# A change to a kernel

A Trainium2 kernel in raw Bass. Each change is traced through the code before it is run; then its result is given, and at the end why.

## The inputs

The reference program's inputs, by name, type and shape:

~~~text
x: float32 [8, 128, 128]
ctx_1024: float32 [8, 128, 128]
mask_Bx1xSxS2_if1: int32 [8, 1, 128, 128]
mask_BxSx1_ff1: float32 [8, 128, 1]
L0_xattn_Wv: float32 [128, 128]
L0_xattn_bv: float32 [128]
L0_xattn_Wk: float32 [128, 128]
L0_xattn_bk: float32 [128]
L0_xattn_Wq: float32 [128, 128]
L0_xattn_bq: float32 [128]
L0_xattn_Wo: float32 [128, 128]
L0_xattn_bo: float32 [128]
L0_xattn_rel_emb: float32 [128, 128]
L0_ffn_clip_x: float32 [1]
L0_ffn_clip_down: float32 [1]
L0_ffn_w_gate: float32 [352, 128]
L0_ffn_w_up: float32 [352, 128]
L0_ffn_w_down: float32 [128, 352]
L1_xattn_wq_w: float32 [128, 128]
L1_xattn_wq_b: float32 [128]
L1_xattn_wk_w: float32 [128, 128]
L1_xattn_wk_b: float32 [128]
L1_xattn_wv_w: float32 [128, 128]
L1_xattn_wv_b: float32 [128]
L1_xattn_wo_w: float32 [128, 128]
L1_xattn_wo_b: float32 [128]
L1_ffn_wqkv: float32 [2, 128, 1536]
L1_ffn_q_scale: float32 [2, 64]
L1_ffn_k_scale: float32 [2, 64]
L1_ffn_wo: float32 [2, 512, 128]
L1_ffn_ln_g: float32 [2, 128]
L1_ffn_ln_b: float32 [2, 128]
L1_ffn_w1: float32 [2, 128, 682]
L1_ffn_b1: float32 [2, 682]
L1_ffn_w2: float32 [2, 341, 128]
L1_ffn_b2: float32 [2, 128]
~~~

## The kernel

This version passes the check below. Parts that the changes do not touch are left out, as marked.

~~~python
from contextlib import ExitStack
import numpy as np
import concourse.bass as bass
from concourse import mybir
F32 = mybir.dt.float32
BF16 = mybir.dt.bfloat16
I32 = mybir.dt.int32
ALU = mybir.AluOpType
ACT = mybir.ActivationFunctionType
AX = mybir.AxisListType
P = 128
NB = 8
T = NB * P
H, D = 16, 8
G, HG = 2, 8
# ... lines 16 to 20 left out
QC = 8
NCH = P // QC
# ... lines 23 to 27 left out
QMAX = 127.0
SOFT = 1.0 / float(np.sqrt(np.float32(D)))
C_IDENT, C_SHIFT, C_BAND, C_ROWMASK, C_ROT, C_END = 0, 128, 256, 384, 392, 392 + 256
A_WQ, A_WK, A_WV, A_WO, A_BV, A_BO, A_BQK, A_REL, A_AM, A_END = 0, 256, 512, 640, 768, 896, 1024, 1028, 1028 + 512, 1548
B_WQ, B_WK, B_WV, B_WO, B_BV, B_BO, B_BQK, B_END = 0, 128, 256, 384, 512, 640, 768, 770
Q_WG, Q_WU, Q_WD, Q_CLIP, Q_END = 0, 384, 768, 1120, 1122
F_QKV, F_WO, F_W1, F_W2, F_B1, F_B2, F_LN, F_SC, F_END = 0, 1536, 2048, 2730, 3114, 3120, 3248, 3250, 3250 + 128
def cross_attention_pack(wq, wk, wv, wo, bq, bk, bv, bo, rel=None, am=None):
    twice = lambda w: np.stack([w.reshape(P, G, 64)] * 2, 2).reshape(P, 256)
    col = lambda b: np.concatenate([b.reshape(G, 64).T] * 2, 0)
    row = lambda b: np.broadcast_to(b, (P, P))
    parts = [twice(wq), twice(wk), wv, wo, row(bv), row(bo), col(bq), col(bk)]
    if rel is not None:
        at = np.clip(np.clip(np.arange(256) - 127, -64, 64) + 64, 0, 127)
        ext = rel[at].T.reshape(G, 64, 256)
        parts += [np.concatenate([ext[g], ext[g]], 0) for g in range(G)] + [am]
# ... lines 44 to 47 left out
def constants():
# ... lines 49 to 53 left out
    c[:, C_ROWMASK:C_ROWMASK + HG] = (np.arange(P)[:, None] % 64) // D == np.arange(HG)[None]
# ... lines 55 to 62 left out
    sign = np.concatenate([-np.ones(32), np.ones(32)]).astype(np.float32)
# ... lines 64 to 66 left out
def build(nc, x_d, ctxT_d, maskT_d, const_d, l0_d, ffn0_d, l1_d, f_d, out_d):
    with ExitStack() as stack:
# ... lines 69 to 71 left out
        def sem(name):
            if name not in sems:
                sems[name] = stack.enter_context(nc.semaphore(name))
            return sems[name]
        X = sb("X", [NB, P])
        zv = sb("zv", [D + 1 + 2 * NB * H * (D + 1)])
        Y = sb("Y", [NB, P])
        ctxT = sb("ctxT", [T])
# ... lines 80 to 84 left out
        ident = const[:, C_IDENT:C_IDENT + P]
# ... lines 86 to 89 left out
        st3 = sb("st3", [3, G, T], BF16)
        stU, stW, stX = (st3[:, k, :, :] for k in range(3))
        rel3 = sb("rel3", [3, G, 256], BF16)
        relU, relW, relX = (rel3[:, k, :, :] for k in range(3))
        blk = sb("blk", [3, HG, NB, P], BF16)
        part = sb("part", [2, T], BF16)
        blk16 = blk[:, :, :, :, :].rearrange("p a b c d -> p (a b c d)")
        RSIZE = RING * 2 * NB * QC * HG
        ring = blk16[:, 0:RSIZE].rearrange("p (r b n q h) -> p r b n q h", r=RING, b=2, n=NB, q=QC)
        part1 = blk16[:, RSIZE:RSIZE + 2 * T].rearrange("p (b t) -> p b t", b=2)
        full = sb("full", [2 * G, T])
        rest = sb("rest", [T])
        St = sb("St", [2, 512])
        PT = sb("PT", [HG * NB * P])
# ... lines 104 to 108 left out
        rec = sb("rec", [NB, HG])
# ... lines 110 to 116 left out
        w_x1 = rest[:, 0:B_END]
        V1 = st3[:, :, :, :].rearrange("p k g t -> p (k g t)").bitcast(F32)[:, 0:NB * H * (D + 1)]\
            .rearrange("p (n h d) -> p n h d", n=NB, h=H)
        less_magic = sb("less_magic", [1])
        ymax = sb("ymax", [2])
        ones = sb("ones", [P])
# ... lines 123 to 131 left out
        sig = sb("sig", [2])
        pmax = sb("pmax", [2])
        gmax = sb("gmax", [2])
        asc = sb("asc", [2])
# ... lines 136 to 138 left out
        m1 = sb("m1", [2, HG])
# ... lines 140 to 155 left out
        ps = stack.enter_context(nc.psum_tensor("ps", [P, 8, 512], F32))
# ... lines 157 to 164 left out
        P1 = view(big, 2048, 2, T)
        HG_ = view(big, 4096, 3, T)
        gelu = view(big, 7168, 4, 256)
        blkf = blk[:, :, :, :, :].rearrange("p a b c d -> p (a b c d)").bitcast(F32)
        OA = full[:, 3, :].rearrange("p (j c) -> p j c", j=2)
        OU = full[:, 3, 0:512].rearrange("p (j c) -> p j c", j=2)
        PA = (view(blkf, 4096, HG, NB, P), view(big, 0, HG, NB, P))
        VPAD = view(blkf, 0, D + 1 + 2 * NB * H * (D + 1))
        kblk = view(blkf, 4096, HG, NB, P)
        R = view(blkf, 0, 2, T)
        SQ = view(blkf, 4096, T)
        T2 = view(blkf, 5120, T)
        QT = view(blkf, 6144, 2, 4, P)
        KT = view(blkf, 7168, 2, 4, P)
        VL = view(blkf, 9216, 3, LH, LD + 1)
        LO = view(blkf, 10776, 2, 512)
        LOT = full[:, 0, 0:512].rearrange("p (a b) -> p a b", a=4)
        hT = full[:, 1, :].rearrange("p (n t) -> p n t", n=NB)
        block = stack.enter_context(nc.Block())
        @block.sync
        def _(sp):
            sp.dma_start(X[:, :, :], x_d).then_inc(sem("x_in"), 16)
            sp.dma_start(ctxT[:, :], ctxT_d).then_inc(sem("ctx_in"), 16)
            sp.dma_start(w_x[:, :], l0_d).then_inc(sem("l0_in"), 16)
            sp.dma_start(const[:, :], const_d).then_inc(sem("const_in"), 16)
            sp.dma_start(maskT, maskT_d).then_inc(sem("mask_in"), 16)
            sp.dma_start(w_f0[:, :], ffn0_d).then_inc(sem("ffn0_in"), 16)
            sp.dma_start(w_f[:, 0, :], f_d[0]).then_inc(sem("f_in"), 16)
            sp.dma_start(w_f[:, 1, :], f_d[1]).then_inc(sem("f_in"), 16)
            sp.wait_ge(sem("st_set"), 3)
            sp.dma_start(w_x1, l1_d).then_inc(sem("l1_in"), 16)
            for done, lo, hi in ((2, 0, 4), (3, 4, 6), (4, 6, 8)):
                sp.wait_ge(sem("result"), done)
                sp.dma_start(out_d[:, lo:hi, :], Z[:, lo:hi, :]).then_inc(sem("stored"), 16)
            sp.wait_ge(sem("stored"), 48)
        @block.tensor
        def _(pe):
            mm, tr = nc.tensor.matmul, nc.tensor.transpose
            def add(out, l, r, start=False):
                return mm(out, l, r, start=start, stop=False, skip_group_check=True)
            def transpose_norm(k):
                for n in range(NB):
                    pe.wait_ge(sem("y"), NB * k + n + 1)
                    i = tr(ps[:, 6 + n // 4, (n % 4) * P:(n % 4 + 1) * P], Y[:, n, :], ident)
                    if n % 4 == 3:
                        i.then_inc(sem("yT_ps"), 1)
            def project(wx, w, src, g, which):
                for c in range(2):
# ... lines 213 to 221 stand in the diff
                pe.wait_ge(sem("o_norm"), 3 + h)
                pe.wait_ge(sem("proj"), 5)
                for n in range(4 * h, 4 * h + 4):
                    i = tr(ps[:, h, (n % 4) * P:(n % 4 + 1) * P], O[:, n, :], ident)
                i.then_inc(sem("oT_ps"), 1)
            def project_first_o(h):
                pe.wait_ge(sem("oT"), 1 + h)
                for n in range(4 * h, 4 * h + 4):
                    i = mm(ps[:, 2 + h, (n % 4) * P:(n % 4 + 1) * P], OT[:, n, :], w_x[:, A_WO:A_WO + P],
                           start=(n % 4 == 0), stop=True, skip_group_check=True)
                i.then_inc(sem("wo_ps"), 1)
            def turn_second_o(h):
                pe.wait_ge(sem("o_norm"), 8 + 4 * h)
                if h == 1:
                    pe.wait_ge(sem("zT"), 1)
                for n in range(4 * h, 4 * h + 4):
                    i = tr(ps[:, 7, (n % 4) * P:(n % 4 + 1) * P], O[:, n, :], ident)
                i.then_inc(sem("oT_ps"), 1)
            def project_second_o(h):
                pe.wait_ge(sem("oT"), 3 + h)
                for n in range(4 * h, 4 * h + 4):
                    i = mm(ps[:, 7, (n % 4) * P:(n % 4 + 1) * P], OT[:, n, :], w_x1[:, B_WO:B_WO + P],
                           start=(n % 4 == 0), stop=True, skip_group_check=True)
                i.then_inc(sem("wo_ps"), 1)
            pe.wait_ge(sem("ctx_in"), 16)
            pe.wait_ge(sem("l0_in"), 16)
            project(w_x, A_WK, ctxT, 0, 0)
            pe.wait_ge(sem("const_in"), 16)
            transpose_norm(0)
            pe.wait_ge(sem("yT"), 2)
            project(w_x, A_WQ, YT, 0, 1)
            project(w_x, A_WK, ctxT, 1, 2)
            pe.wait_ge(sem("proj"), 2)
            pe.wait_ge(sem("query_rest"), 1)
            project(w_x, A_WQ, YT, 1, 1)
            values(0)
            def score_chunk(c):
                g, q = c // NCH, (c % NCH) * QC
                if c >= 4:
                    pe.wait_ge(sem("expd"), c - 3)
                if c == 0:
                    pe.wait_ge(sem("st_set"), 2)
                    pe.wait_ge(sem("lower"), 2)
                elif c == 2:
                    pe.wait_ge(sem("proj"), 4)
                elif c == NCH:
                    pe.wait_ge(sem("st_set"), 3)
                pe.wait_ge(sem("ring"), c + 1)
                bank = ps[:, c % 4, :].rearrange("p (n q h) -> p n q h", q=QC, n=NB)
                add(bank, ident_b[:, :], pen_b[:, :, q:q + QC].rearrange("p n (q o) -> p n q o", o=1)
                    .to_broadcast([P, NB, QC, HG]), start=True)
# ... lines 273 to 277 left out
                    for rl, b in ((relU, 0), (relW, 0), (relX, 1)):
                        last = add(bank[:, :, i, :], rl[:, g, off:off + P], ring[:, c % RING, b, :, i, :])
                last.then_inc(sem("scores"), 1)
            def turn_chunk(c):
                pe.wait_ge(sem("st_copied"), c + 1)
                if c == 0:
                    pe.wait_ge(sem("proj"), 3)
                if c >= 2:
                    pe.wait_ge(sem("chunk_max"), c - 1)
                for j in range(4):
                    i = tr(turned_b[:, c % 2, P * j:P * (j + 1)], St_b[:, c % 2, P * j:P * (j + 1)], ident_b[:, :])
                i.then_inc(sem("turned"), 1)
            def shift_chunk(c):
                pe.wait_ge(sem("chunk_max"), c + 1)
                for j in range(4):
                    i = add(ps[:, c % 4, P * j:P * (j + 1)],
                            mneg[:, c % 2, j:j + 1].to_broadcast([P, P]), negid_b[:, :])
                i.then_inc(sem("shifted"), 1)
            def weigh_values(g, n):
                if n == 0:
                    pe.wait_ge(sem("expd"), NCH * (g + 1))
                if n == 0 and g == 0:
                    pe.wait_ge(sem("v"), 1)
                    pe.wait_ge(sem("value_ones"), 1)
                if n % 4 == 0 and g == 1:
                    pe.wait_ge(sem("o_norm"), n // 4 + 1)
                for h in range(HG):
                    r = 32 * (h // 2)
                    at = (D + 1) * (1 + 2 * (H * n + HG * g + h) - h % 2)
                    i = mm(ps[r:r + 2 * (D + 1), 6 + n // 4, P * (n % 4):P * (n % 4 + 1)], VP0[:, at:at + 2 * (D + 1)],
                           PA[g][:, h, n, :], start=(n % 4 == 0 and h % 2 == 0), stop=True, skip_group_check=True)
                if n % 4 == 3:
                    i.then_inc(sem("o_ps"), 1)
            def turn_outputs_back(g, c):
                pe.wait_ge(sem("oa_taken"), 2 * g + c + 1)
                for k in range(4):
                    i = tr(ps[:, 6 + c, P * k:P * (k + 1)], OA[:, c, P * k:P * (k + 1)], ident)
                i.then_inc(sem("oa_back"), 1)
            pe.wait_ge(sem("consts_b"), 1)
            pe.wait_ge(sem("penalties"), 1)
            for c in range(G * NCH + 2):
                if c < G * NCH:
                    score_chunk(c)
                if 1 <= c <= G * NCH:
                    turn_chunk(c - 1)
                if c >= 2:
                    shift_chunk(c - 2)
                if 18 <= c < 26:
# ... lines 326 to 345 stand in the diff
                    i = tr(ps[:, 4, 192 * m + 64 * t:192 * m + 64 * t + r // 2].bitcast(BF16),
                           wq_i[0:r, m, t, :], ident_b[0:r, 0:r])
            i.then_inc(sem("wqT_ps"), 1)
            pe.wait_ge(sem("wq"), 7)
            for t, r in enumerate(FT0):
                tr(ps[0:r, 5, 64 * t:64 * (t + 1)].bitcast(BF16),
                   wd_i[:, P * t:P * t + r], ident_b[:, :])
# ... lines 353 to 369 stand in the diff
                    pe.wait_ge(sem("xq"), c + 1)
                if u >= 2:
                    pe.wait_ge(sem("hid"), u - 1)
                for m in range(2):
                    i = mm(ps[0:r, 2 * (u % 2) + m, :], wqT[:, m, P * t:P * t + r],
                           xq[:, 512 * c:512 * (c + 1)], start=True, stop=True)
                i.then_inc(sem("gateup"), 1)
            spread_max(1)
            unread(9, 0)
            for n in range(NB):
                if n % 4 == 0:
                    if n == 4:
                        unread(2, 0)
                    pe.wait_ge(sem("hq"), 3 * (n // 4 + 1))
                for t, r in enumerate(FT0):
                    i = mm(ps[:, 6 + n // 4, (n % 4) * P:(n % 4 + 1) * P], hq[0:r, t, P * n:P * (n + 1)],
                           wdT[0:r, t, :], start=(n % 4 == 0 and t == 0), stop=(t == 2), skip_group_check=True)
                if n % 4 == 3:
                    i.then_inc(sem("down_ps"), 1)
            def queries1(h):
                for n in range(4 * h, 4 * h + 4):
                    pe.wait_ge(sem("y"), 2 * NB + n + 1)
                    i = tr(ps[:, 6 + h, (n % 4) * P:(n % 4 + 1) * P], Y[:, n, :], ident)
                i.then_inc(sem("yT_ps"), 1)
                if h == 0:
                    unread(3, 0)
                pe.wait_ge(sem("yT"), 5 + h)
                mm(ps[:, 4 + h, :], w_x1[:, B_WQ:B_WQ + P], YT[:, 512 * h:512 * (h + 1)], start=True, stop=True)\
                    .then_inc(sem("proj_ps"), 1)
            def scores1(n, c):
                if n == 0:
                    pe.wait_ge(sem("proj"), 6)
                    pe.wait_ge(sem("key_blocks"), 1)
                else:
                    pe.wait_ge(sem("less_max"), 2 * n - 1 + c)
                if n == 4:
                    pe.wait_ge(sem("proj"), 7)
                for g in range(G):
                    r = 64 * g
                    i = mm(ps[:, 2 * c + g, :].rearrange("p (h k) -> p h k", h=4),
                           full[r:r + 64, 2, P * n:P * (n + 1)], kblk[r:r + 64, 4 * c:4 * c + 4, n, :],
                           start=True, stop=True)
                i.then_inc(sem("scores1"), 1)
            def turn1(u):
                pe.wait_ge(sem("exp1"), u + 1)
                if u == 0:
                    pe.wait_ge(sem("proj"), 7)
                for c in range(2):
                    if u >= 1:
                        pe.wait_ge(sem("pt1"), 2 * (u - 1) + c + 1)
                    for j in range(4):
                        i = tr(ps[:, 4 + c, P * j:P * (j + 1)], S1[:, u % 2, P * (4 * c + j):P * (4 * c + j + 1)], ident)
                    i.then_inc(sem("turned1"), 1)
            def weigh1(u):
# ... lines 424 to 426 left out
                for h in range(HG):
                    g, r = h // 4, 32 * (h % 4)
                    at = (D + 1) * (1 + 2 * (H * n + HG * g + 4 * c + h % 4) - g)
                    if h % 4 == 0:
                        pe.wait_ge(sem("pt1"), 2 * u + h // 4 + 1)
                    i = mm(ps[r:r + 2 * (D + 1), 6, P * c:P * (c + 1)], VPAD[:, at:at + 2 * (D + 1)],
# ... lines 433 to 435 left out
            def turn_back(n):
# ... lines 437 to 443 left out
                for k in range(G):
                    i = tr(ps[:, 7, P * k:P * (k + 1)], OU[:, n % 2, P * k:P * (k + 1)], ident)
                i.then_inc(sem("o_back"), 1)
            def turn_first_z():
                pe.wait_ge(sem("o_norm"), 9)
                for n in range(4):
                    pe.wait_ge(sem("z_in"), n + 1)
                    i = tr(ps[:, 7, n * P:(n + 1) * P], Z[:, n, :], ident)
                i.then_inc(sem("zT_ps"), 1)
            def turn_second_z():
                pe.wait_ge(sem("lexp"), 2)
                for n in range(4, NB):
                    pe.wait_ge(sem("z_in"), n + 1)
                    i = tr(ps[:, 4, (n % 4) * P:(n % 4 + 1) * P], Z[:, n, :], ident)
                i.then_inc(sem("zT_ps"), 1)
            def turn_next_z(i, q):
# ... lines 460 to 462 left out
                for n in range(2):
                    t = tr(ps[:, 4, P * n:P * (n + 1)], Z[:, 2 * j + n, :], ident)
                t.then_inc(sem("zT_ps"), 1)
            hidden_done = [0]
            def qkv(i, lo=0, hi=3):
                l, n = divmod(i, NB)
                pe.wait_ge(sem("zT"), n // 4 + 1 if l == 0 else 3 + n // 2)
                if i == 0:
                    pe.wait_ge(sem("less_max"), G * NB - 1 if hi == 2 else G * NB)
# ... lines 472 to 476 left out
                for c in range(lo, hi):
                    m = mm(ps[:, c, :], hT[:, n, :], w_f[:, l, F_QKV + 512 * c:F_QKV + 512 * (c + 1)], start=True, stop=True)
                    if c >= 1:
                        m.then_inc(sem("qk_ps") if c == 1 else sem("v_tile_ps"), 1)
            def turn_qk(i):
# ... lines 482 to 488 left out
                for c in range(2):
                    for j in range(4):
                        t = tr(ps[:, 5 + c, P * j:P * (j + 1)], R[:, i % 2, P * (4 * c + j):P * (4 * c + j + 1)], ident)
                t.then_inc(sem("qkT_ps"), 1)
            def score(i):
# ... lines 494 to 496 left out
                for c in range(2):
                    add(ps[:, 3 + c, :], ident_b[:, :],
                        band_b[:, :].rearrange("p (o k) -> p o k", o=1).to_broadcast([P, 4, P]), start=True)
# ... lines 500 to 503 left out
            def shift(i):
                pe.wait_ge(sem("lmax"), i + 1)
                for c in range(2):
                    m = add(ps[:, 3 + c, :], ident_b[:, :],
                            lneg[:, i % 2, 4 * c:4 * c + 4].rearrange("p (h o) -> p h o", o=1).to_broadcast([P, 4, P]))
                m.then_inc(sem("lshifted"), 1)
            def turn_o(i):
# ... lines 511 to 515 left out
                for j in range(4):
                    t = tr(ps[:, 7, P * j:P * (j + 1)], LO[:, i % 2, P * j:P * (j + 1)], ident)
                t.then_inc(sem("loT_ps"), 1)
            def project_o(i):
                pe.wait_ge(sem("loT"), i + 1)
                for j in range(4):
                    m = mm(ps[:, 7, 0:P], LOT[:, j, :], w_f[:, i // NB, F_WO + P * j:F_WO + P * (j + 1)],
                           start=(j == 0), stop=(j == 3))
                m.then_inc(sem("lwo_ps"), 1)
            def turn_p(i):
# ... lines 526 to 528 left out
                for c in range(2):
                    for j in range(4):
                        t = tr(ps[:, 5 + c, P * j:P * (j + 1)], S1[:, i % 2, P * (4 * c + j):P * (4 * c + j + 1)], ident)
                    t.then_inc(sem("pT_ps"), 1)
            def weigh(i):
                pe.wait_ge(sem("qkv_read"), i + 1)
                for h in range(LH):
# ... lines 536 to 538 left out
                    m = mm(ps[:, 5 + h // 4, 65 * (h % 4):65 * (h % 4 + 1)], P1[:, i % 2, P * h:P * (h + 1)],
                           VL[:, i % 3, s, :], start=(h % 4 == 0), stop=True, skip_group_check=True)
                m.then_inc(sem("lo_ps"), 1)
            def shift_tokens(i, q):
# ... lines 543 to 547 left out
                mm(ps[:, 3, 0:P].rearrange("p (n e) -> p n e", n=2), const[:, C_SHIFT:C_SHIFT + P],
                   Z[:, 2 * j:2 * j + 2, 64:128], start=True, stop=True).then_inc(sem("shift_ps"), 1)
            def turn_norm(i, q):
                j = q % 4
                pe.wait_ge(sem("lexp"), min(i + 1, 2 * NB))
                for n in range(2):
                    pe.wait_ge(sem("y"), 3 * NB + 2 * q + n + 1)
                    t = tr(ps[:, 3, P * n:P * (n + 1)], Y[:, 2 * j + n, :], ident)
                t.then_inc(sem("yT_ps"), 1)
            def hidden(i, q):
# ... lines 558 to 564 left out
                for t, r in enumerate(FT1):
                    for m in range(2):
                        x = mm(ps[0:r, t, 256 * m:256 * (m + 1)], w_f[:, l, F_W1 + HID * m + P * t:F_W1 + HID * m + P * t + r],
                               YT[:, 256 * j:256 * (j + 1)], start=(m == 0), stop=True, skip_group_check=True)
                    x.then_inc(sem("w1_ps"), 1)
            def down(i, q):
# ... lines 571 to 575 left out
                for n in range(2):
                    for t, r in enumerate(FT1):
                        m = mm(ps[:, 7, P * n:P * (n + 1)], HG_[0:r, t, P * (2 * j + n):P * (2 * j + n + 1)],
# ... lines 579 to 676 left out
        def _(dve):
            v = nc.vector
            done = [0]
            def step(i):
                i.then_inc(sem("dve_steps"), 1)
                done[0] += 1
            def settle():
                dve.wait_ge(sem("dve_steps"), done[0])
            def norm(k, src, dst, name, lo=0, hi=NB):
                moments(k, src, lo, hi)
                normalise(k, src, dst, name, lo, hi)
            def moments(k, src, lo, hi):
                for n in range(lo, hi):
                    step(v.bn_stats(stats[:, n, :], src[:, n, :]))
                settle()
                for n in range(lo, hi):
                    step(v.bn_aggr(mv[:, n, :], stats[:, n, :]))
                settle()
                v.tensor_scalar(ve[:, lo:hi], mv[:, lo:hi, 1], EPS, None, ALU.add).then_inc(sem("ln_var"), 1)
            def normalise(k, src, dst, name, lo, hi):
                dve.wait_ge(sem("ln_var"), k + 1)
                dve.wait_ge(sem("ln_root"), k + 1)
                newton(ve[:, lo:hi], r0[:, lo:hi], nt[:, :, lo:hi], rstd[:, lo:hi])
                for n in range(lo, hi):
                    v.tensor_scalar(dst[:, n, :], src[:, n, :], mv[:, n, 0:1], rstd[:, n:n + 1],
                                    ALU.subtract, ALU.mult).then_inc(sem(name), 1)
            def newton(x, r, tmp, out):
                step(v.tensor_tensor(tmp[:, 0, :], r, r, ALU.mult))
                settle()
                step(v.scalar_tensor_tensor(tmp[:, 1, :], tmp[:, 0, :], -0.5, x, ALU.mult, ALU.mult))
                settle()
                step(v.scalar_tensor_tensor(out, tmp[:, 1, :], 1.5, r, ALU.add, ALU.mult))
                settle()
            def split_key_step(k):
                if k == 0:
                    step(v.tensor_tensor(rest[:, :], full[:, 1, :], stU[:, 1, :], ALU.subtract))
                elif k == 1:
                    step(v.tensor_copy(stW[:, 1, :], rest[:, :]))
                elif k == 2:
                    step(v.tensor_tensor(stX[64:128, 1, :], rest[64:128, :], stW[64:128, 1, :], ALU.subtract))
                else:
                    v.tensor_copy(stX[0:64, 1, :], stU[0:64, 1, :]).then_inc(sem("st_set"), 1)
            def split_query_step(k):
                if k == 0:
                    step(v.tensor_copy(high_b, full[:, 3, :]))
                elif k == 1:
                    step(v.tensor_tensor(rest[:, :], full[:, 3, :], high_b, ALU.subtract))
                elif k == 2:
                    step(v.tensor_copy(part1[:, 0, :], rest[:, :]))
                elif k == 3:
                    step(v.tensor_tensor(part1[0:64, 1, :], rest[0:64, :], part1[0:64, 0, :], ALU.subtract))
                else:
                    step(v.tensor_copy(part1[0:64, 0, :], high_b[0:64, :]))
                    step(v.tensor_copy(part1[64:128, 1, :], high_b[64:128, :]))
            def set_ring(c):
                g, q = c // NCH, (c % NCH) * QC
                src = (part, part1)[g][:, :, :].rearrange("p b (n t o) -> p (b n) t o", n=NB, o=1)[:, :, q:q + QC, :]
                keep = const[:, C_ROWMASK:C_ROWMASK + HG].rearrange("p (x y h) -> p x y h", x=1, y=1)
                v.tensor_tensor(ring[:, c % RING, :, :, :, :].rearrange("p b n q h -> p (b n) q h"),
                                src.to_broadcast([P, 2 * NB, QC, HG]), keep.to_broadcast([P, 2 * NB, QC, HG]),
                                ALU.mult).then_inc(sem("ring"), 1)
            def take_values(a):
                dve.wait_ge(sem("v_ps"), a + 1)
# ... lines 740 to 746 stand in the diff
                        step(i)
                i.then_inc(sem("v"), 1)
            def divide(g, c):
                dve.wait_ge(sem("oa_back"), 2 * g + c + 1)
                o = ps[:, 6 + c, :].rearrange("p (x r) -> p x r", r=32)[:, :, 0:2 * (D + 1)]\
                    .rearrange("p x (k d) -> p x k d", k=2)
                r = rec[:, 4 * c:4 * c + 4, :]
                halves = r.rearrange("p n (j k) -> p (n j) k", k=2)
                step(v.reciprocal(halves, o[:, :, :, D]))
                settle()
                step(v.tensor_tensor(r, r, w_x[:, A_AM + 4 * c:A_AM + 4 * c + 4].rearrange("p (n o) -> p n o", o=1)
                                     .to_broadcast([P, 4, HG]), ALU.mult))
                settle()
                for k in range(2):
                    out = O[:, 4 * c:4 * c + 4, 64 * g:64 * (g + 1)].rearrange("p n (j k d) -> p n j k d", k=2, d=D)
                    i = v.tensor_tensor(out[:, :, :, k, :], o[:, :, k, 0:D].rearrange("p (n j) d -> p n j d", n=4),
                                        halves[:, :, k:k + 1].rearrange("p (n j) o -> p n j o", n=4).to_broadcast([P, 4, 4, D]),
                                        ALU.mult)
                    if k == 0:
                        step(i)
                i.then_inc(sem("o_norm"), 1)
            def add_projection(a, c):
                dve.wait_ge(sem("bias_added"), a + 1)
                dve.wait_ge(sem("wo_ps"), 2 * a + c + 1)
                x = X[:, 4 * c:4 * c + 4, :]
                v.tensor_tensor(x, ps[:, (2 + c, 7)[a], :].rearrange("p (n e) -> p n e", n=4), x, ALU.add)\
                    .then_inc(sem("res_added"), 1)
                dve.wait_ge(sem("res_added"), 4 * a + c + 1)
            def quantise(src, inv, tmp, out, name=None):
                step(v.tensor_scalar(tmp, src, inv, MAGIC, ALU.mult, ALU.add))
                settle()
                step(v.tensor_scalar(tmp, tmp, MAGIC - QMAX - 1.0, MAGIC + QMAX, ALU.max, ALU.min))
                settle()
                i = v.tensor_scalar(out, tmp, MAGIC, None, ALU.subtract)
                i.then_inc(sem(name), 1) if name else step(i)
            def quantise_raw(src, inv, tmp, name):
                step(v.tensor_scalar(tmp, src, inv, MAGIC, ALU.mult, ALU.add))
                settle()
                v.tensor_scalar(tmp, tmp, MAGIC - QMAX - 1.0, MAGIC + QMAX, ALU.max, ALU.min).then_inc(sem(name), 1)
            def key_block(h):
                if h == 0:
                    dve.wait_ge(sem("proj"), 5)
                i = v.tensor_scalar(kblk[:, h, :, :], full[:, 0, :].rearrange("p (n t) -> p n t", n=NB),
                                    const[:, C_ROWMASK + h:C_ROWMASK + h + 1], None, ALU.mult)
                if h < HG - 1:
                    step(i)
                else:
                    i.then_inc(sem("key_blocks"), 1)
            def quantise_weight(k):
                if k == 0:
                    dve.wait_ge(sem("ffn0_in"), 16)
                r = P if k == 6 else FT0[k % 3]
                src = w_f0[:, Q_WD:Q_WD + I0] if k == 6 else w_f0[0:r, Q_WG + P * k:Q_WG + P * (k + 1)]
                out = wd_i[:, :] if k == 6 else wq_i[0:r, k // 3, k % 3, :]
                tmp = wtmp if k == 6 else wtmp[0:r, 0:P]
                sc, inv = wsc[0:r, k:k + 1], winv[0:r, k:k + 1]
                step(v.tensor_reduce(sc, src, AX.X, ALU.max, apply_absolute_value=True))
                settle()
                step(v.tensor_scalar(sc, sc, 1.0 / QMAX, None, ALU.mult))
                settle()
                step(v.reciprocal(inv, sc))
                settle()
                quantise(src, inv, tmp, out, "wq")
            step(v.memset(ones[:, :], 1.0))
# ... lines 811 to 814 left out
            norm(0, X, Y, "y")
            dve.wait_ge(sem("const_in"), 16)
            step(v.tensor_copy(ident_b[:, :], ident))
            step(v.tensor_scalar(negid_b[:, :], ident, -1.0, None, ALU.mult))
# ... lines 819 to 825 left out
            settle()
            step(v.tensor_copy(flat(relW), rest[:, 0:512]))
            settle()
            v.tensor_tensor(flat(relX[64:128]), rest[64:128, 0:512], flat(relW[64:128]), ALU.subtract).then_inc(sem("st_set"), 1)
            dve.wait_ge(sem("mask_in"), 16)
            v.tensor_scalar(pen_b[:, :, :].rearrange("p n q -> p (n q)"), maskT, 0, MASKED,
                            ALU.is_equal, ALU.mult).then_inc(sem("penalties"), 1)
            dve.wait_ge(sem("proj"), 1)
            dve.wait_ge(sem("st_set"), 1)
            two = lambda b: ps[:, b:b + 2, :].rearrange("p b c -> p (b c)")
            step(v.scalar_tensor_tensor(rest[:, :], two(0), w_x[:, A_BQK + 2:A_BQK + 3], stU[:, 0, :], ALU.add, ALU.subtract))
            settle()
            step(v.tensor_copy(stW[:, 0, :], rest[:, :]))
            settle()
            v.tensor_tensor(stX[64:128, 0, :], rest[64:128, :], stW[64:128, 0, :], ALU.subtract).then_inc(sem("st_set"), 1)
            dve.wait_ge(sem("proj"), 2)
            dve.wait_ge(sem("st_set"), 2)
            v.scalar_tensor_tensor(rest[:, :], two(2), w_x[:, A_BQK:A_BQK + 1], high_b, ALU.add, ALU.subtract)\
                .then_inc(sem("query_rest"), 1)
            dve.wait_ge(sem("query_rest"), 1)
            step(v.tensor_copy(part[:, 0, :], rest[:, :]))
            settle()
            step(v.tensor_tensor(part[0:64, 1, :], rest[0:64, :], part[0:64, 0, :], ALU.subtract))
            settle()
            step(v.tensor_copy(part[0:64, 0, :], high_b[0:64, :]))
            settle()
            dve.wait_ge(sem("query_high"), 1)
            for c in range(RING - 1):
                set_ring(c)
            dve.wait_ge(sem("value_ones"), 1)
            take_values(0)
            for c in range(G * NCH):
                if c in (NCH + 8, NCH + 12):
                    divide(0, (c - NCH - 8) // 4)
                dve.wait_ge(sem("turned"), c + 1)
                if c >= 2:
                    dve.wait_ge(sem("shifted"), c - 1)
                v.tensor_reduce(mneg[:, c % 2, :], turned_b[:, c % 2, :].rearrange("p (j k) -> p j k", j=4),
                                AX.X, ALU.max).then_inc(sem("chunk_max"), 1)
                if c + RING - 1 < G * NCH:
                    if c >= 1:
                        dve.wait_ge(sem("scores"), c)
                    if c + RING - 1 == NCH:
                        settle()
                    set_ring(c + RING - 1)
                if 3 <= c < 8:
                    if c == 3:
                        dve.wait_ge(sem("proj"), 4)
                    settle()
                    split_query_step(c - 3)
                if 8 <= c < 12:
                    settle()
                    split_key_step(c - 8)
                if c == NCH + 1:
                    dve.wait_ge(sem("clip_exp"), 1)
# ... lines 881 to 913 stand in the diff
            activation_scale(0)
            for c in range(2):
                dve.wait_ge(sem("yT"), 3 + c)
# ... lines 917 to 923 stand in the diff
                h = HID0[0:r, t, 512 * c:512 * (c + 1)]
                dve.wait_ge(sem("silu"), u + 1)
                v.scalar_tensor_tensor(h, ps[0:r, 2 * (u % 2) + 1, :], gusc[0:r, 3 + t:4 + t], silu[0:r, u % 2, :],
                                       ALU.mult, ALU.mult).then_inc(sem("hid"), 1)
                dve.wait_ge(sem("hid"), u + 1)
                step(v.tensor_reduce(hmax[0:r, u:u + 1], h, AX.X, ALU.max, apply_absolute_value=True))
            settle()
            v.tensor_reduce(pmax[:, 1:2], hmax[:, :], AX.X, ALU.max).then_inc(sem("pmax"), 1)
            activation_scale(1)
            for c in range(2):
                for t, r in enumerate(FT0):
                    quantise_raw(HID0[0:r, t, 512 * c:512 * (c + 1)], ainv[0:r, 1:2],
                                 HID0[0:r, t, 512 * c:512 * (c + 1)], "hq_raw")
            def add_feed_forward(c):
                dve.wait_ge(sem("down_ps"), c + 1)
                t = St[:, c, :].rearrange("p (n e) -> p n e", n=4)
                x = X[:, 4 * c:4 * c + 4, :]
                step(v.scalar_tensor_tensor(t, ps[:, 6 + c, :].rearrange("p (n e) -> p n e", n=4), asc[:, 1:2],
                                            sdrow[:, :].rearrange("p (o e) -> p o e", o=1).to_broadcast([P, 4, P]),
                                            ALU.mult, ALU.mult))
                settle()
                v.tensor_tensor(x, t, x, ALU.add).then_inc(sem("res_added"), 1)
                dve.wait_ge(sem("res_added"), 3 + c)
            add_feed_forward(0)
            moments(3, X, 0, 4)
            normalise(3, X, Y, "y", 0, 4)
            add_feed_forward(1)
            moments(4, X, 4, NB)
            normalise(4, X, Y, "y", 4, NB)
            def divide_batch(n):
                dve.wait_ge(sem("o_back"), n + 1)
                o = ps[:, 7, 0:2 * P].rearrange("p (x c) -> p x c", c=32)[:, :, 0:2 * (D + 1)]                    .rearrange("p x (k c) -> p x k c", k=2)
                r = rec[:, 2 * (n % 2):2 * (n % 2) + 2, :].rearrange("p x (j k) -> p (x j) k", k=2)
                step(v.reciprocal(r, o[:, :, :, D]))
                settle()
                v.tensor_tensor(O[:, n, :].rearrange("p (k x d) -> p x k d", k=2, d=D), o[:, :, :, 0:D],
                                r.rearrange("p x (k o) -> p x k o", o=1).to_broadcast([P, H // 2, 2, D]),
                                ALU.mult).then_inc(sem("o_norm"), 1)
            for u in range(G * NB):
                s = ps[:, 2 * (u % 2):2 * (u % 2) + 2, :].rearrange("p b (h k) -> p (b h) k", k=P)
                dve.wait_ge(sem("scores1"), u + 1)
                step(v.tensor_reduce(m1[:, u % 2, :], s, AX.X, ALU.max))
                settle()
                if u >= 2:
                    dve.wait_ge(sem("turned1"), 2 * (u - 1))
                v.tensor_tensor(S1[:, u % 2, :].rearrange("p (h k) -> p h k", h=HG), s,
                                m1[:, u % 2, :].rearrange("p (h o) -> p h o", o=1).to_broadcast([P, HG, P]),
                                ALU.subtract).then_inc(sem("less_max"), 1)
                if u == 13:
                    add_projection(1, 0)
                    moments(5, X, 0, 4)
# ... lines 975 to 979 left out
                elif u == 14:
                    normalise(5, X, Z, "z_in", 0, 4)
            heads = lambda t: t.rearrange("p (s h j) -> p s h j", s=2, h=LH)
            def rotate(i):
# ... lines 984 to 991 left out
                step(v.tensor_tensor(heads(R[:, i % 2, :]), u, tab[:, 0].to_broadcast([P, 2, LH, LD]), ALU.mult))
                t2 = heads(T2)
                step(v.tensor_tensor(t2[:, :, :, 0:32], u[:, :, :, 32:64],
                                     tab[:, 1, :, :, 0:32].to_broadcast([P, 2, LH, 32]), ALU.mult))
                v.tensor_tensor(t2[:, :, :, 32:64], u[:, :, :, 0:32],
                                tab[:, 1, :, :, 32:64].to_broadcast([P, 2, LH, 32]), ALU.mult)\
                    .then_inc(sem("rotated"), 1)
                settle()
                dve.wait_ge(sem("rotated"), i + 1)
                step(v.tensor_tensor(R[:, i % 2, :], R[:, i % 2, :], T2, ALU.add))
                step(v.tensor_reduce(ss[:, :], SQ.rearrange("p (h j) -> p h j", j=LD), AX.X, ALU.add))
                settle()
                v.tensor_scalar(ss[:, :], ss[:, :], 1e-24, None, ALU.max).then_inc(sem("ss"), 1)
            def unit_norm(i):
# ... lines 1006 to 1008 left out
                v.tensor_tensor(r, r, lr[:, :].rearrange("p (h o) -> p h o", o=1).to_broadcast([P, 2 * LH, LD]),
                                ALU.mult).then_inc(sem("rope"), 1)
            def largest(i):
# ... lines 1012 to 1014 left out
                v.tensor_reduce(lneg[:, i % 2, :], ps[:, 3:5, :].rearrange("p b (h k) -> p (b h) k", k=P),
                                AX.X, ALU.max, negate=True).then_inc(sem("lmax"), 1)
# ... lines 1017 to 1022 left out
            def divide_output(i):
# ... lines 1024 to 1026 left out
                settle()
                if i >= 2:
                    dve.wait_ge(sem("loT_ps"), i - 1)
                v.tensor_tensor(LO[:, i % 2, :].rearrange("p (h b d) -> p b h d", b=2, h=4), o[:, :, :, 0:LD],
                                lrec[:, :].rearrange("p (b h o) -> p b h o", b=2, h=4).to_broadcast([P, 2, 4, LD]),
                                ALU.mult).then_inc(sem("lo_norm"), 1)
            def gate(q):
                l, j = divmod(q, 4)
                for t, r in enumerate(FT1):
                    dve.wait_ge(sem("gelu"), 3 * q + t + 1)
                    v.scalar_tensor_tensor(HG_[0:r, t, 256 * j:256 * (j + 1)], ps[0:r, t, 0:256],
                                           w_f[0:r, l, F_B1 + t:F_B1 + t + 1], gelu[0:r, (3 * q + t) % 4, :],
                                           ALU.add, ALU.mult).then_inc(sem("ghid"), 1)
# ... lines 1040 to 1049 left out
            def quarter_rows(q):
                normalise(7 + q, O, Y, "y", 2 * (q % 4), 2 * (q % 4) + 2)
# ... lines 1052 to 1057 left out
            for i in range(2 * NB):
# ... lines 1059 to 1071 left out
                if i == 1:
                    normalise(6, X, Z, "z_in", 4, NB)
                if i + 2 < 2 * NB:
                    rotate(i + 2)
                if i == 0:
                    add_projection(1, 1)
                    moments(6, X, 4, NB)
# ... lines 1079 to 1092 left out
        def _(act):
            a = nc.scalar.activation
            done = [0]
            def step(i):
                i.then_inc(sem("act_steps"), 1)
                done[0] += 1
            def settle():
                act.wait_ge(sem("act_steps"), done[0])
            def root(x, tmp, out, name):
                step(a(tmp, x, ACT.Ln))
                settle()
# ... lines 1104 to 1113 left out
            def take_projection(k, w, slot, bank, bias, first=None):
                act.wait_ge(sem("proj_ps"), k + 1)
# ... lines 1116 to 1134 left out
            act.wait_ge(sem("proj_ps"), 1)
# ... lines 1136 to 1138 left out
            act.wait_ge(sem("proj_ps"), 2)
# ... lines 1140 to 1149 left out
            for i in range(G * NCH + 2):
# ... lines 1151 to 1153 left out
                if i < G * NCH:
# ... lines 1155 to 1158 left out
                if i >= 2:
                    c, q = i - 2, (i - 2) % NCH * QC
                    act.wait_ge(sem("shifted"), c + 1)
                    a(PA[c // NCH][:, :, :, q:q + QC], ps[:, c % 4, :].rearrange("p (n q h) -> p h n q", q=QC, n=NB),
                      ACT.Exp, scale=SOFT).then_inc(sem("expd"), 1)
                if i in (22, 26):
                    take_outputs(0, (i - 22) // 4)
            take_projection(4, w_x1, 0, 0, B_BQK + 1)
# ... lines 1167 to 1198 left out
            for c in range(2):
# ... lines 1200 to 1202 left out
                act.wait_ge(sem("proj_ps"), 6 + c)
                a(full[:, 2, 512 * c:512 * (c + 1)], ps[:, 4 + c, :], ACT.Identity, bias=w_x1[:, B_BQK:B_BQK + 1])\
# ... lines 1205 to 1256 left out
            def take_shifted_half(q):
                j = q % 4
                settle()
# ... lines 1260 to 1281 left out
            U = G * NB
# ... lines 1283 to 1356 left out
        def _(pool):
            g_ = nc.gpsimd
            row = lambda t: t.rearrange("p (o e) -> p o e", o=1).to_broadcast([P, NB, P])
# ... lines 1360 to 1363 left out
            def add_bias(k, bo, y):
                pool.wait_ge(sem("y"), y)
                g_.tensor_tensor(X[:, :, :], X[:, :, :], row(bo), ALU.add).then_inc(sem("bias_added"), 1)
            pool.wait_ge(sem("l0_in"), 16)
            pool.wait_ge(sem("scores"), NCH + 2)
# ... lines 1369 to 1375 left out
            pool.wait_ge(sem("l1_in"), 16)
            add_bias(1, w_x1[:, B_BO:B_BO + P], 3 * NB)
# ... lines 1378 to 1383 left out
            for l in range(2):
                sc = w_f[:, l, F_SC:F_SC + P].rearrange("p (s j) -> p s j", s=2)
                g_.tensor_tensor(tabs[:, l, 0, :, :], rot[:, 0], sc, ALU.mult).then_inc(sem("pool_steps"), 1)
                for k in (0, 32):
                    i = g_.tensor_tensor(tabs[:, l, 1, :, k:k + 32], rot[:, 1, :, k:k + 32], sc[:, :, 32 - k:64 - k], ALU.mult)
                    i.then_inc(sem("tables") if l == 1 and k == 32 else sem("pool_steps"), 1)
            pool.wait_ge(sem("scores1"), G * NB)
            g_.memset(VL[:, :, :, LD:LD + 1], 1.0).then_inc(sem("local_zeroed"), 1)
            bias_row = lambda t: t.rearrange("p (o e) -> p o e", o=1).to_broadcast([P, 2, P])
            for q in range(8):
                l, j = divmod(q, 4)
                z, x = Z[:, 2 * j:2 * j + 2, :], X[:, 2 * j:2 * j + 2, :]
# ... lines 1396 to 1402 left out
def kernel(**inputs):
# ... lines 1404 to 1423 left out
    arrays = {
        "x": c(i["x"].transpose(1, 0, 2)), "ctxT": c(i["ctx_1024"].transpose(2, 0, 1).reshape(P, T)),
# ... lines 1426 to 1435 left out
~~~

## The check

Each version is built for the chip and then run in the instruction-level simulator with its race detector on. The run must end, and the outputs must be finite and agree with the reference within bounds. A version can fail by a data race, a semaphore race, a deadlock, NaN or inf, wrong values, a read of memory that it has not written, or a refusal by the build. The simulator fills memory that was never written with NaN and refuses most reads of bytes that still belong to an earlier tile.

## Change 1, to the kernel above

~~~diff
--- before.py
+++ after.py
@@ -213,9 +213,13 @@
                     i = mm(ps[:, 2 * which + c, :], wx[:, w + P * g:w + P * (g + 1)],
                            src[:, 512 * c:512 * (c + 1)], start=True, stop=True)
                 i.then_inc(sem("proj_ps"), 1)
+            def second_keys(c):
+                i = mm(ps[:, c, :], w_x1[:, B_WK:B_WK + P], ctxT[:, 512 * c:512 * (c + 1)], start=True, stop=True)
+                if c == 1:
+                    i.then_inc(sem("proj_ps"), 1)
             def values(a):
                 for n in range(NB):
-                    i = mm(ps[:, (6, 4)[a] + n // 4, (n % 4) * P:(n % 4 + 1) * P], ctxT[:, P * n:P * (n + 1)],
+                    i = mm(ps[:, (6, 0)[a] + n // 4, (n % 4) * P:(n % 4 + 1) * P], ctxT[:, P * n:P * (n + 1)],
                            (w_x[:, A_WV:A_WV + P], w_x1[:, B_WV:B_WV + P])[a], start=(n % 4 == 0), stop=True, skip_group_check=True)
                 i.then_inc(sem("v_ps"), 1)
             def turn_first_o(h):
@@ -326,20 +330,16 @@
                     weigh_values(0, c - 18)
                 if c in (23, 27):
                     turn_outputs_back(0, (c - 23) // 4)
-                if c == G * NCH:
-                    pe.wait_ge(sem("l1_in"), 16)
-                    pe.wait_ge(sem("expd"), G * NCH - 2)
-                    project(w_x1, B_WK, ctxT, 0, 0)
-            pe.wait_ge(sem("chunk_max"), G * NCH)
-            values(1)
+            pe.wait_ge(sem("l1_in"), 16)
+            second_keys(0)
+            second_keys(1)
             for n in range(NB):
                 weigh_values(1, n)
                 if n == 5:
                     turn_outputs_back(1, 0)
+            turn_first_o(0)
             turn_outputs_back(1, 1)
-            turn_first_o(0)
             project_first_o(0)
-            pe.wait_ge(sem("v"), 2)
             for m in range(2):
                 for t, r in enumerate(FT0):
                     pe.wait_ge(sem("wq"), 3 * m + t + 1)
@@ -353,17 +353,17 @@
             mm(ps[:, 5, 192:192 + P], wsc[:, 6:7].to_broadcast([P, P]), ident, start=True, stop=True).then_inc(sem("wqT_ps"), 1)
             turn_first_o(1)
             project_first_o(1)
+            values(1)
             transpose_norm(1)
             def unread(n, bank):
                 for k in range(n):
                     mm(ps[:, bank, :], ident_b[:, :], rel3[:, 0, :, :].rearrange("p g c -> p (g c)"), start=True, stop=True)
             def spread_max(k):
                 pe.wait_ge(sem("pmax"), k + 1)
-                tr(ps[0:1, 5, 0:P], pmax[:, k:k + 1], ident).then_inc(sem("pmaxT"), 1)
-                pe.wait_ge(sem("gmax"), k + 1)
-                mm(ps[:, 5, P:P + 1], ones[0:1, :], gmax[0:1, k:k + 1], start=True, stop=True).then_inc(sem("spread"), 1)
+                mm(ps[:, 5, 0:P], pmax[:, k:k + 1].to_broadcast([P, P]), ident, start=True, stop=True).then_inc(sem("spread"), 1)
             pe.wait_ge(sem("wqT"), 6)
             spread_max(0)
+            pe.wait_ge(sem("v"), 2)
             for u in range(6):
                 c, t, r = u // 3, u % 3, FT0[u % 3]
                 if t == 0:
@@ -740,7 +740,7 @@
                 for c in range(2):
                     rows = VP0[:, D + 1:].rearrange("p (n h d) -> p n h d", n=NB, h=H)
                     i = v.tensor_tensor((rows, V1)[a][:, 4 * c:4 * c + 4, :, 0:D],
-                                        ps[:, (6, 4)[a] + c, :].rearrange("p (n h d) -> p n h d", n=4, h=H),
+                                        ps[:, (6, 0)[a] + c, :].rearrange("p (n h d) -> p n h d", n=4, h=H),
                                         (w_x[:, A_BV:A_BV + P], w_x1[:, B_BV:B_BV + P])[a].rearrange("p (o h d) -> p o h d", o=1, h=H)
                                         .to_broadcast([P, 4, H, D]), ALU.add)
                     if c == 0:
@@ -881,33 +881,32 @@
                     step(v.tensor_scalar(sig[:, :], clipe[:, :], 1.0, None, ALU.add))
                     settle()
                     step(v.reciprocal(sig[:, :], sig[:, :]))
-                if c in (19, 20, 21, 22, 24, 29, 30):
-                    quantise_weight((19, 20, 21, 22, 24, 29, 30).index(c))
+                if c in (19, 20, 21, 22, 24, 25, 29):
+                    quantise_weight((19, 20, 21, 22, 24, 25, 29).index(c))
             step(v.memset(V1[:, :, :, D:D + 1], 1.0))
-            take_values(1)
             for h in range(3):
                 key_block(h)
             divide(1, 0)
-            for h in range(3, 6):
-                key_block(h)
+            key_block(3)
             divide(1, 1)
+            key_block(4)
             add_projection(0, 0)
             moments(1, X, 0, 4)
+            normalise(1, X, Y, "y", 0, 4)
             add_projection(0, 1)
             moments(2, X, 4, NB)
-            normalise(1, X, Y, "y", 0, 4)
+            take_values(1)
             normalise(2, X, Y, "y", 4, NB)
-            dve.wait_ge(sem("y"), 2 * NB)
             for c in range(2):
+                dve.wait_ge(sem("y"), NB + 4 * c + 4)
                 step(v.tensor_reduce(ymax[:, c:c + 1], Y[:, 4 * c:4 * c + 4, :], AX.XY, ALU.max, apply_absolute_value=True))
             settle()
             v.tensor_tensor(pmax[:, 0:1], ymax[:, 0:1], ymax[:, 1:2], ALU.max).then_inc(sem("pmax"), 1)
             def activation_scale(k):
-                dve.wait_ge(sem("pmaxT"), k + 1)
-                v.tensor_reduce(gmax[0:1, k:k + 1], ps[0:1, 5, 0:P], AX.X, ALU.max).then_inc(sem("gmax"), 1)
                 dve.wait_ge(sem("spread"), k + 1)
-                settle()
-                step(v.tensor_scalar(asc[:, k:k + 1], ps[:, 5, P:P + 1], sig[:, k:k + 1], 1.0 / QMAX, ALU.mult, ALU.mult))
+                step(v.tensor_reduce(gmax[:, k:k + 1], ps[:, 5, 0:P], AX.X, ALU.max))
+                settle()
+                step(v.tensor_scalar(asc[:, k:k + 1], gmax[:, k:k + 1], sig[:, k:k + 1], 1.0 / QMAX, ALU.mult, ALU.mult))
                 settle()
                 step(v.reciprocal(ainv[:, k:k + 1], asc[:, k:k + 1]))
                 settle()
@@ -917,7 +916,7 @@
                 quantise_raw(YT[:, 512 * c:512 * (c + 1)], ainv[:, 0:1], YT[:, 512 * c:512 * (c + 1)], "xq_raw")
             v.tensor_scalar(gusc[:, :], wsc[:, 0:6], asc[:, 0:1], None, ALU.mult).then_inc(sem("gu_scale"), 1)
             dve.wait_ge(sem("gu_scale"), 1)
-            for h in range(6, HG):
+            for h in range(5, HG):
                 key_block(h)
             for u in range(6):
                 c, t, r = u // 3, u % 3, FT0[u % 3]
~~~

### Trace

1. The hunks in order.
 - PE, new `second_keys(c)`: banks 0 and 1, reads `w_x1` and `ctxT`, increments `proj_ps` at c == 1. `values(1)` moves from banks 4/5 to 0/1.
 - PE in the score loop and after it: the block at `c == G * NCH` goes, with `wait_ge(l1_in, 16)`, `wait_ge(expd, G*NCH - 2)` and `project`. `chunk_max` and `v` waits go. `second_keys(0)`, `second_keys(1)` follow the loop; `turn_first_o(0)` moves ahead of `turn_outputs_back(1, 1)`.
 - PE: `values(1)` now before `transpose_norm(1)`; `spread_max` becomes one matmul into bank 5, columns 0:128; `pmaxT` and the PE wait on `gmax` go; `wait_ge(v, 2)` before the gate/up loop.
 - DVE `take_values`: banks 0/1 for a == 1.
 - DVE: weights quantised at c = 19, 20, 21, 22, 24, 25, 29; key blocks, normalise and `take_values(1)` reordered; `ymax` waits per half; `activation_scale` reduces on all partitions.
 - DVE: last key blocks are 5 to 7.

2. `second_keys` count and shapes. Output is [128, 512] fp32, one bank, c = 0 and 1. One increment of `proj_ps` after c == 1, the same count as `project`. `take_projection(4, ...)` waits `proj_ps` 5: four earlier projects plus this one give 5. The weights slice `B_WK:B_WK + P` is bytes from the l1 DMA, and `pe.wait_ge(sem("l1_in"), 16)` stands before it. This closes.

3. Are the former readers of banks 0 and 1 finished when `second_keys` writes? Chunk c uses bank c % 4, so bank 0 last held chunk 28 and bank 1 chunk 29. The last readers are on ScalarE: `a(PA[...], ps[:, c % 4, :]..., ACT.Exp ...).then_inc(sem("expd"), 1)`, with c = 28 in ACT trip i = 30 and c = 29 in trip i = 31. `expd` reaches 29 and 30 with them. The removed wait was `expd >= 30`, exactly those two.

4. What PE has waited for by then. `score_chunk(31)` waits `expd` 28, which covers chunks 0 to 27 only. `turn_chunk(31)` waits `st_copied` 32. `shift_chunk(31)`, the last of the loop (c = 33), waits `chunk_max` 32. DVE's reduction 31 waits `turned` 32 and `shifted` 30. `oa_taken` 2, waited at c = 27, comes from `take_outputs(0, 1)` in ACT trip 26. No PE wait names `expd` above 28 before `second_keys`; `weigh_values(1, 0)` waits `expd` 32, but it stands after both calls.

5. Can the order come transitively through `st_copied`? The copying lines stand inside the left-out lines 1155 to 1158, under `if i < G * NCH`. The engine must be ScalarE: GpSimd has no PSUM access, and no printed DVE line increments `st_copied`. A copy of chunk i in trip i precedes `if i >= 2:` in the same trip. Trip 30: copy 30, exp 28. Trip 31: copy 31, exp 29. Trip 32: exp 30. So `st_copied` 32 comes after exp 28 in the ACT queue, which the Trainium skill's PSUM page describes as strict FIFO. Exp 29 comes after copy 31, so nothing that follows from `st_copied` 32 says that exp 29 has run.

6. Could exp 29 be forced early some other way? It needs `shifted` 30, which PE gives in trip c = 31. Then after copy 31 two branches run side by side. Branch one: ACT exp 29 reads all 512 columns of bank 1. Branch two: PE turns chunk 31, DVE reduces it (`chunk_max` 32), PE shifts it, passes `l1_in`, writes bank 0 and then bank 1. `l1_in` is fed by a DMA that waits only for `st_set` 3, raised no later than DVE chunk 11, so it holds nothing. DVE's reduction 31 waits for nothing on the exp side: `shifted` 30 is a PE count, and the quantise steps up to c = 29 wait on DVE or on the ffn0 DMA. No edge from exp 29 to the write exists.

7. Is this a collision of the kind the check looks for? PE writes bank 1 over all 128 partitions and ACT reads bank 1 over all 128, the same bytes. The Trainium skill's PSUM page says a TensorE write and a ScalarE read of one bank and quadrant at once raise an error, and that the hardware does not arbitrate. Even if branch two is usually slower, no semaphore orders the pair, so the race stands on the order relation alone.

8. `values(1)` in banks 0/1. Before it PE issues `turn_first_o(0)` and `(1)` into those banks, after `proj` 5, which frees the key projection. Their readers raise `oT`; `project_first_o(1)` waits `oT` 2 before `values(1)`. The later gate/up u = 0 writes banks 0/1 after `wait_ge(v, 2)`, raised when DVE has read both banks. Closed.

9. Does moving `turn_first_o(0)` deadlock? It waits `o_norm` 3, made by `divide(1, 0)`, which waits `oa_back` 3, issued at n == 5 before it. `divide(1, 0)` follows key blocks 0 to 2, which wait `proj` 5, reachable from `second_keys`. `turn_outputs_back(1, 1)` then gives `oa_back` 4 for `divide(1, 1)`. `take_values(1)` waits `v_ps` 2; PE reaches it after `project_first_o(1)`, which needs `oT` 2 and `o_norm` 4, both earlier on DVE. `normalise(1)` waits `ln_root` 2; the ACT order of that root is among left-out lines, but its input `ln_var` 2 comes from `moments(1)` just before. No printed cycle.

10. `spread_max`. Result[m, n] = sum over k of pmax[k] * ident[k, n] = pmax[n] in every row; the DVE maximum over 128 columns is the global maximum on each partition. `gmax` is declared `[2]`, so `gmax[:, k:k + 1]` is valid on 128 partitions; `step` and `settle` precede its read. Bank 5 columns 0:128 held weight transposes, and `pe.wait_ge(sem("wqT"), 6)` stands first; the copier's lines are left out.

11. Remaining DVE pieces. `ymax` half c waits `y` 12 and 16, the values after `normalise(1)` and `normalise(2)`. Key blocks are 0 to 2, 3, 4, then 5 to 7, all eight, with `key_blocks` raised at h == 7. Seven quantise trips keep seven `wq` increments, the last at c = 29, in the loop before any consumer stalls DVE. `V1` overlays `st3`; its writes come after the loop, past `turned` 32 and so past scores 31. All close.

12. Weighing. The arithmetic, counts and later bank reuse hold. The removed `expd >= 30` leaves `second_keys(1)` writing bank 1 with no order against ACT's exp of chunk 29, which stands behind the copy that releases PE. It is met right after the score loop, ahead of any output. The one hidden piece, lines 1155 to 1158, would have to hold the copy back past exp 29, which the printed trip order excludes. The forecast is a data race on PSUM bank 1.

Verdict before the run: it fails with a data race (chance of passing: 5 in 100).

### Result

The version failed with a data race.

~~~text
PsumBankConflict: PSUM bank conflict (core 0): PE WRITE(ps) and the earlier Activation READ(ps) both use PSUM bank 1, partitions 0-31, and nothing orders them: the earlier instruction is Activation instruction #77 and engine PE is only synchronized with Activation instructions through #76.
Prior Instruction I-5748 : ACT Activation wait:S[shifted]>=30 out=[dt.float32@PT_set+104:[[8192, 128], [128, 64], [1, 8]]] in=[dt.float32@ps_set+512:[[4096, 128], [1, 8], [8, 64]], 0, 0.3535533966440824, 0] func=ActivationFunctionType.Exp  update:S[expd]++1
Current Instruction I-2173 :  PE Matmult out=[dt.float32@ps_set+512:[[4096, 128], [1, 512]]] in=[dt.float32@ctxT_set+512:[[1024, 128], [1, 512]], dt.float32@rest_set+128:[[1024, 128], [1, 128]]] start_tensor_calc=True stop_tensor_calc=True tile_size=(128, 128) tile_position=(0, 0)  update:S[proj_ps]++1
~~~

## Why change 1 failed

Another version passed the same check. Against the failing version:

~~~diff
--- before.py
+++ after.py
@@ -331,6 +331,7 @@
                 if c in (23, 27):
                     turn_outputs_back(0, (c - 23) // 4)
             pe.wait_ge(sem("l1_in"), 16)
+            pe.wait_ge(sem("expd"), G * NCH - 2)
             second_keys(0)
             second_keys(1)
             for n in range(NB):
~~~

The change deletes the block that held `pe.wait_ge(sem("expd"), G * NCH - 2)` and puts `second_keys(0)`, `second_keys(1)` after the score loop behind `l1_in` alone. `second_keys(1)` writes bank 1, `ps[:, c, :]` with c = 1. That bank last held score chunk 29, since chunk c uses bank c % 4, and its last reader is the ScalarE exp of chunk 29, which waits `shifted` 30 and raises `expd` to 30.

PE's largest `expd` wait before the write is 28, in `score_chunk(31)`. Its later waits in the loop run through `st_copied` 32 and `chunk_max` 32, and these do not follow from that exp. The message agrees: PE is synchronized with Activation instructions only through #76, and the exp waiting `S[shifted]>=30` is #77.

The repair puts `pe.wait_ge(sem("expd"), G * NCH - 2)`, that is 30, before both calls. This orders the exps of chunks 28 and 29 before the writes to banks 0 and 1, so it is a cure.

The deciding rule comes from the message and the Trainium skill's PSUM page: two engines on one bank and quadrant need an order, and the hardware does not arbitrate. By that page an overlap on a chip raises an error and gives the reader wrong data. Whether the two would overlap in time there was not run.

The trace in hindsight. Steps 3 to 6 decided it: bank 1, chunk 29, `expd` 30 needed and 28 waited for. The message confirms the pair and the transitive argument of step 5, which places exp 29 behind copy 31 in ACT's queue. Step 5 rested on left-out lines 1155 to 1158 for the copy's place; the boundary between #76 and #77 fits it.

One clause of step 9 is false: `oT` 2 is not raised "earlier on DVE", since no DVE line between `divide(1, 1)` and `take_values(1)` increments `oT`; only `o_norm` 4 comes from there, and the `oT` increments stand in left-out lines. The verdict did not rest on it. Steps 9 and 10 leaned on left-out ACT lines for `ln_root` and the `wqT` copies. The passing version keeps those parts unchanged, so in the simulator the doubts about a deadlock and about bank 5 are settled.

To carry over. When a block is removed together with its semaphore wait and its PSUM write is moved, find the last reader of each reused bank and the exact count that reader raises. Then check that some remaining wait of the writer implies that count, since a copy made earlier in the reader's queue does not.
